# A change to a kernel

A Trainium2 kernel in raw Bass. Each change is traced through the code before it is run; then its result is given, and at the end why.

## The inputs

From the reference program:

~~~python
kernel_name = 'mk_xattn_ffn_d1_seqx_r2_80f759'
_drawn_inputs = setup_inputs
def setup_inputs(seed: int=0):
    np.random.seed(seed)
    _w = jnp.asarray
    def _rec_inputs():
        import jax
        import jax.numpy as jnp
        _rk = jax.random.key(seed)
        x = -0.000125 + 0.9999 * jax.random.normal(jax.random.fold_in(_rk, 1), (8, 100, 512), jnp.float32)
        _lenS = 100 - jax.random.randint(jax.random.fold_in(_rk, 7), (8,), 0, max(1, 100 // 4) + 1, jnp.int32)
        _lenS2 = 722 - jax.random.randint(jax.random.fold_in(_rk, 8), (8,), 0, max(1, 722 // 4) + 1, jnp.int32)
        _ctx_1024P = jax.random.normal(jax.random.fold_in(_rk, 11), (8, 16, 512), jnp.float32)
        _ctx_1024c = jax.random.dirichlet(jax.random.fold_in(_rk, 511), 0.3 * jnp.ones((16,), jnp.float32), (8, 722))
        _ctx_1024t = jnp.einsum('bsk,bkd->bsd', _ctx_1024c, _ctx_1024P)
        _ctx_1024t = _ctx_1024t * jax.lax.rsqrt(jnp.mean(jnp.square(_ctx_1024t)) + 1e-12) * 0.953939
        ctx_1024 = -1.78809e-06 + 0.0312453 * (_ctx_1024t + 0.3 * jax.random.normal(jax.random.fold_in(_rk, 611), (8, 722, 512), jnp.float32))
        return (x, ctx_1024)
    x, ctx_1024 = _rec_inputs()
    def _L0_xattn_setup():
        import jax, jax.numpy as jnp
        import numpy as np
        E, T, H, F = (16, 1024, 512, 2048)
        key = jax.random.key(seed)
        kx, k1, k2, k3 = jax.random.split(key, 4)
        s = 1.0 / np.sqrt(H)
        return {'x': jax.random.normal(kx, (E, T, H), dtype=jnp.float32), 'w1': jax.random.normal(k1, (E, F, H), dtype=jnp.float32) * s, 'v1': jax.random.normal(k2, (E, F, H), dtype=jnp.float32) * s, 'w2': jax.random.normal(k3, (E, F, H), dtype=jnp.float32) * s}
    _L0_xattn_all = _L0_xattn_setup()
    _L0_xattn_in = {k: v for k, v in _L0_xattn_all.items() if k in ()}
    del _L0_xattn_all
    def _L0_ffn_setup():
        import jax, jax.numpy as jnp
        import numpy as np
        B, S, D, F, E = (2, 1024, 512, 1024, 16)
        key = jax.random.key(seed)
        k = jax.random.split(key, 4)
        scale1 = float(np.sqrt(2.0 / D))
        scale2 = float(np.sqrt(2.0 / F))
        return {'h': jax.random.normal(k[0], (B, S, D), dtype=jnp.float32), 'router_w': jax.random.normal(k[1], (D, E), dtype=jnp.float32) * (1.0 / np.sqrt(D)), 'w1': jax.random.normal(k[2], (E, D, F), dtype=jnp.float32) * scale1, 'b1': jnp.zeros((E, F), dtype=jnp.float32), 'w2': jax.random.normal(k[3], (E, F, D), dtype=jnp.float32) * scale2, 'b2': jnp.zeros((E, D), dtype=jnp.float32)}
    _L0_ffn_all = _L0_ffn_setup()
    _L0_ffn_in = {k: v for k, v in _L0_ffn_all.items() if k in ('router_w', 'w1', 'b1', 'w2', 'b2')}
    del _L0_ffn_all
    return {'x': x, 'ctx_1024': ctx_1024, 'L0_ffn_router_w': _L0_ffn_in['router_w'], 'L0_ffn_w1': _L0_ffn_in['w1'], 'L0_ffn_b1': _L0_ffn_in['b1'], 'L0_ffn_w2': _L0_ffn_in['w2'], 'L0_ffn_b2': _L0_ffn_in['b2']}
def setup_inputs(seed=0):
    import zlib
    import numpy as np
    out = dict(_drawn_inputs(seed))
    spreads = {'L0_ffn_b1': (0.0, 0.416), 'L0_ffn_b2': (0.0, 0.407)}
    factors = {}
    for name, (base, spread) in spreads.items():
        noise = np.random.default_rng([zlib.crc32(name.encode()), seed]).standard_normal(out[name].shape)
        drawn = base * np.exp(spread * noise) if base else spread * noise
        out[name] = jnp.asarray(drawn.astype(out[name].dtype))
    for name, factor in factors.items():
        out[name] = (out[name] * factor).astype(out[name].dtype)
    return out
~~~

## The kernel

This version passes the check below. Parts that the changes do not touch are left out, as marked.

~~~python
from contextlib import ExitStack
import numpy as np
import concourse.bass as bass
from concourse import mybir
F32 = mybir.dt.float32
I32 = mybir.dt.int32
U32 = mybir.dt.uint32
ALU = mybir.AluOpType
ACT = mybir.ActivationFunctionType
AX = mybir.AxisListType
P = 128
NB, T, D, S = 8, 100, 512, 722
E, F = 16, 1024
TOK = NB * T
KD = D // P
KF = F // P
SC = -(-S // P)
CW = [min(P, S - P * c) for c in range(SC)]
HC = SC // 2
SA = HC * P
REST = CW[-1] // 16 * 16
U = 32
Q = P // U
DQ = D // Q
FQ = F // Q
CAP = TOK + U
PER = CAP // U
NCOL = E * PER
MAXU = E - 1 + -(-(TOK - E + 1) // U)
XW = DQ + 3
ROW = Q * XW
SLOTS = 4
XR = 8
AHEAD = 4
TAB = MAXU + 1 + AHEAD
EPS = 1e-5
EARLY = (0, 0, 1, 1, 1, 2, 4, 2)
C_ID, C_NH = 0, P
C_ONE = P + 1
C_TRI = C_ONE + P
C_EM = C_TRI + T
C_Q = C_EM + E
C_PAD = C_Q + 1
PADS = E // Q
C_OWN = C_PAD + PADS
C_UPTO = C_OWN + Q
C_J = C_UPTO + E * E
C_TOK = C_J + TAB
C_SEL = C_TOK + NB
C_ALL = C_SEL + P
# ... lines 51 to 66 left out
def build(nc, x, ctx_main, ctx_rest, ctxT_a, ctxT_b, router, w1, b1, w2, b2, consts, out):
    rows = nc.dram_tensor("rows", (E * CAP, ROW), F32).ap()
    tok_at = nc.dram_tensor("tok_at", (U, NCOL), U32).ap()
    tok_cells = tok_at.rearrange("t (c o) -> (t c) o", o=1)
    out_q = out.rearrange("b t (q d) -> (b t q) d", q=Q)
    with ExitStack() as stack:
        def sb(name, shape, dt=F32):
            return stack.enter_context(nc.sbuf_tensor(name, shape, dt))
        def sem(name):
            return stack.enter_context(nc.semaphore(name))
        def sems(name, n):
            return [sem(f"{name}{i}") for i in range(n)]
        W1 = sb("W1", [P, SLOTS, KD, F])
        W2 = sb("W2", [P, SLOTS, KF, D])
        con = sb("con", [P, C_ALL])
        rw = sb("rw", [P, KD, E])
        b1s = sb("b1s", [P, E, KF])
        toks = sb("toks", [T, NB], U32)
        area = sb("area", [P, 2 * (SC * D + KD * S)])
# ... lines 86 to 88 left out
                  for lo, hi in ((0, SA), (SA, S))] for h in halves]
        xs4 = sb("xs4", [P, 4, D])
        xin, xn = xs4[0:T, 0:3, :], xs4[0:T, 3, :]
        tn = sb("tn", [T, D])
        xnT = sb("xnT", [P, KD, T])
        hidT = sb("hidT", [P, SC, T])
        tT = sb("tT", [P, KD, T])
        row = sb("row", [T, 2, ROW])
        bn_x, ag_x, ve_x, rs_x = sb("bn_x", [T, 6]), sb("ag_x", [T, 2]), sb("ve_x", [T, 1]), sb("rs_x", [T, 1])
        bn_t, ag_t, ve_t, rs_t = sb("bn_t", [T, 6]), sb("ag_t", [T, 2]), sb("ve_t", [T, 1]), [
            row[:, i, :].rearrange("p (q d) -> p q d", q=Q)[:, :, DQ + 2] for i in range(2)]
        top, cand, who, gate = sb("top", [T, 1]), sb("cand", [T, E]), sb("who", [T, 1]), sb("gate", [T, 1])
        hot, hot_sum = sb("hot", [T, E]), sb("hot_sum", [T, E])
        rank_tmp, rank = sb("rank_tmp", [T, E]), sb("rank", [T, 1])
        pos = [sb(f"pos{i}", [T, 1], U32) for i in range(2)]
# ... lines 104 to 107 left out
        colof, eof = sb("colof", [1, TAB + 1], I32), sb("eof", [1, TAB], I32)
        last_but_two = sb("last_but_two", [1, 1], I32)
        warm = sb("warm", [1, 1])
# ... lines 111 to 118 left out
        xr = part(0, XR * XW).rearrange("p (r d) -> p r d", r=XR)
        cur, curT = part(0, DQ), part(0, KD * U)
        h_pre, hT = part(0, KF * U), part(0, KF * U)
        y_out = part(0, 2 * DQ).rearrange("p (r d) -> p r d", r=2)
        b2s = xs4[:, :, :].rearrange("p a d -> p (a d)").rearrange("p (e d) -> p e d", e=E)
        b2q = part(1, E * DQ)[0:Q, :]
# ... lines 125 to 128 left out
        id_out = sb("id_out", [P, NCOL], U32)
        no_tok = id_out[0:U]
        ident, neg_half = con[:, C_ID:C_ID + P], con[0:T, C_NH:C_NH + 1]
        ones, tri = con[0:T, C_ONE:C_ONE + P], con[0:T, C_TRI:C_TRI + T]
        e_low = con[0:T, C_EM:C_EM + E]
        pad_low, own = con[:, C_PAD:C_PAD + PADS], con[:, C_OWN:C_OWN + Q]
        quarter = con[:, C_Q:C_Q + 1]
# ... lines 136 to 138 left out
        sel = con[0:Q, C_SEL:C_SEL + P]
        bank = [stack.enter_context(nc.psum_tensor(f"bank{i}", [P, 512], F32)) for i in range(8)]
        p_xa, p_xb, p_xn, p_t, p_att, p_lg, p_rk, p_y = bank
        p_h, p_blk, p_b2 = p_xa, p_xn, (p_xb, p_att, p_t, p_y)
# ... lines 143 to 147 left out
        s_row, s_cell, s_id = sems("s_row", 2), sems("s_cell", 2), sem("s_id")
        s_x1ps, s_tps, s_lgps = sems("s_x1ps", 2), sem("s_tps"), sem("s_lgps")
        s_xnps, s_att, s_rkps, s_cntps = sem("s_xnps"), sem("s_att"), sem("s_rkps"), sem("s_cntps")
        s_padv, s_pad_at, s_pad, s_nothing = sem("s_padv"), sem("s_pad_at"), sems("s_pad", PADS), sem("s_nothing")
        s_no_tokv, s_toks = sem("s_no_tokv"), sem("s_toks")
        s_gelu, s_tT, s_hidT = sems("s_gelu", 2), sem("s_tT"), sems("s_hidT", 2)
        s_tanh, s_xnT = sem("s_tanh"), sem("s_xnT")
        s_bnx, s_agx, s_vex, s_rsx, s_xn = (sem(n) for n in ("s_bnx", "s_agx", "s_vex", "s_rsx", "s_xn"))
        s_bnt, s_agt, s_vet, s_rst, s_t = (sem(n) for n in ("s_bnt", "s_agt", "s_vet", "s_rst", "s_t"))
        s_x2, s_top, s_cand, s_who, s_hot = (sem(n) for n in ("s_x2", "s_top", "s_cand", "s_who", "s_hot"))
        s_mean, s_sum, s_rank, s_pos, s_bits, s_cellv, s_gate = (
            sem(n) for n in ("s_mean", "s_sum", "s_rank", "s_pos", "s_bits", "s_cellv", "s_gate"))
        s_tab, s_plan, s_idv = sem("s_tab"), sem("s_plan"), sem("s_idv")
        s_ld, s_land, s_blk = sems("s_ld", 2), sem("s_land"), sem("s_blk")
        s_conl, s_rw, s_b1 = sem("s_conl"), sem("s_rw"), sem("s_b1")
        s_empty, s_b2ps, s_b2v = sem("s_empty"), sem("s_b2ps"), sem("s_b2v")
        s_hp, s_y, s_cur, s_hT, s_hb, s_act = (sem(n) for n in ("s_hp", "s_y", "s_cur", "s_hT", "s_hb", "s_act"))
        s_next = sem("s_next")
        s_prep, s_yo, s_at_out, s_y_free = sem("s_prep"), sem("s_yo"), sem("s_at_out"), sem("s_y_free")
        s_done = sems("s_done", 2)
        s_apart_v, s_apart_p, s_apart_a, s_apart_t = (sem(f"s_apart_{n}") for n in "vpat")
        block = stack.enter_context(nc.Block())
        def units(eng):
            return eng.value_load(ends[0:1, E - 1:E], min_val=E, max_val=MAXU)
        def load_unit(eng, j, at, signal):
            col = eng.value_load(colof[0:1, bass.ds(j + 1, 1)], min_val=0, max_val=NCOL - 1)
            eng.dma_start(xr[:, at, :].rearrange("p o d -> p (o d)"),
                          rows[bass.ds(col * U, U), :].rearrange("t (q d) -> q t d", q=Q)).then_inc(signal, 16)
        @block.sync
        def _(sp):
            def load_x(b):
                sp.dma_start(xin[:, b % 3, :], x[b]).then_inc(s_x[b % 3], 16)
# ... lines 180 to 191 left out
            def load_weights(n):
                for _ in range(n):
                    load_half(*next(early_weights))
# ... lines 195 to 208 left out
            for b in range(NB):
# ... lines 210 to 219 left out
                if b + 3 < NB:
                    sp.wait_ge(s_x2, b + 1)
                    load_x(b + 3)
                if b == NB - 2:
                    sp.wait_ge(s_x1ps[1], NB - 1)
                    sp.dma_start(b2q.rearrange("q (e d) -> q e d", e=E),
                                 b2.rearrange("e (q d) -> q e d", q=Q)).then_inc(s_b2, 16)
            sp.wait_ge(s_att, NB)
            load_weights(4 * SLOTS - sum(EARLY))
            sp.wait_ge(s_plan, 1)
            with sp.Fori(1, E // SLOTS) as g:
                for s in range(SLOTS):
# ... lines 232 to 234 left out
                    first, second = (w[one].rearrange("o p k f -> (o p) k f") for w in (w1, w2))
                    sp.wait_ge(s_hp, before)
                    load_half(W1[:, s], first, s_w1[s], 0)
                    load_half(W1[:, s], first, s_w1[s], 1)
# ... lines 239 to 242 left out
        def _(pe):
            def transpose_rows(src, dst, signal):
                for k in range(KD):
                    last = nc.tensor.transpose(dst[:, T * k:T * k + T], src[:, P * k:P * k + P], ident[0:T, 0:T])
                last.then_inc(signal, 1)
            def transpose_t(b):
                for q in range(Q):
                    last = nc.tensor.transpose(p_t[:, T * q:T * q + T], tn[:, DQ * q:DQ * q + DQ],
                                               ident[0:T, 0:T])
                last.then_inc(s_tps, 1)
            def x1_products(b, part):
                pe.wait_ge(s_ctxT[b % 2][part], 16 * (b // 2) + 16)
                for c in range(HC):
                    n = CW[HC * part + c]
                    for k in range(KD):
                        last = nc.tensor.matmul((p_xa, p_xb)[part][0:n, T * c:T * c + T],
                                                ctxTs[b % 2][part][:, k, P * c:P * c + n], xnT[:, k, :],
                                                start=(k == 0), stop=(k == KD - 1))
                last.then_inc(s_x1ps[part], 1)
            def attention(b, cs):
                for c in cs:
                    last = nc.tensor.matmul(p_att[0:T, :], hidT[0:CW[c], c, :], cxs[b % 2][0:CW[c], c, :],
                                            start=(c == 0), stop=(c == SC - 1))
                    if c == SC - 1:
                        last.then_inc(s_att, 1)
            def logits(b):
                pe.wait_ge(s_tT, b + 1)
                for k in range(KD):
                    last = nc.tensor.matmul(p_lg[0:T, 0:E], tT[:, k, :], rw[:, k, :],
                                            start=(k == 0), stop=(k == KD - 1))
                last.then_inc(s_lgps, 1)
            def ranks(b):
                pe.wait_ge(s_hot, b + 1)
                pe.wait_ge(s_sum, b + 1)
                nc.tensor.matmul(p_rk[0:T, 0:E], tri, hot[:, :], start=True, stop=False)
                nc.tensor.matmul(p_rk[0:T, 0:E], ones[:, 0:T], hot_sum[:, :], start=False, stop=True).then_inc(s_rkps, 1)
            pe.wait_ge(s_con0, 16)
            pe.wait_ge(s_xn, 1)
            transpose_rows(xn, p_xn, s_xnps)
            pe.wait_ge(s_zero, 1)
            for b in range(NB):
                pe.wait_ge(s_xnT, b + 1)
                x1_products(b, 0)
                x1_products(b, 1)
                if b > 0:
                    pe.wait_ge(s_t, b)
                    transpose_t(b - 1)
                if b + 1 < NB:
                    pe.wait_ge(s_xn, b + 2)
                    transpose_rows(xn, p_xn, s_xnps)
                pe.wait_ge(s_hidT[0], b + 1)
                pe.wait_ge(s_ctx[b % 2], 48 * (b // 2) + 48)
                attention(b, [0, 1])
                if b == 1:
                    pe.wait_ge(s_rw, 16)
                if b > 0:
                    logits(b - 1)
                attention(b, [2])
                pe.wait_ge(s_hidT[1], b + 1)
                attention(b, [3, 4])
                if b > 0:
                    ranks(b - 1)
                attention(b, [5])
            pe.wait_ge(s_t, NB)
            transpose_t(NB - 1)
            logits(NB - 1)
            ranks(NB - 1)
            nc.tensor.matmul(p_lg[:, 0:E], ones, hot_sum[:, :], start=True, stop=False)
            nc.tensor.matmul(p_lg[:, 0:E], ones, hot[:, :], start=False, stop=True).then_inc(s_cntps, 1)
            pe.wait_ge(s_x2, NB)
            pe.wait_ge(s_b2, 16)
            for i, ps in enumerate(p_b2):
                last = nc.tensor.matmul(ps[:, :], sel, b2q[:, D * i:D * i + D], start=True, stop=True)
            last.then_inc(s_b2ps, 1)
            def first_layer(j, slot, loaded):
                pe.wait_ge(s_cur, j + 1)
                for k in range(KD):
                    if loaded is not None and k % 2 == 0:
                        pe.wait_ge(s_w1[slot][k // 2], loaded)
                    for q in range(Q):
                        mine = W1[:, slot, k, :].rearrange("p (c q i) -> p c q i", c=KF, q=Q)[:, :, q, :]
                        last = nc.tensor.matmul(p_h[U * q:U * q + U, 0:FQ], curT[:, U * k:U * k + U], mine,
                                                start=(k == 0), stop=(k == KD - 1), tile_position=(0, U * q))
                last.then_inc(s_hp, 1)
# ... lines 327 to 366 left out
        def _(act):
            def copy_rows(src, dst, wait, signal, b):
                act.wait_ge(wait, b + 1)
                nc.scalar.copy(dst[:, :, :], src[:, 0:KD * T].rearrange("p (k t) -> p k t", k=KD)).then_inc(signal, 1)
# ... lines 371 to 374 left out
                nc.scalar.activation(hidT[:, HC * part:HC * part + HC, :].rearrange("p c t -> p (c t)"),
                                     (p_xa, p_xb)[part][:, 0:HC * T], ACT.Gelu_apprx_tanh).then_inc(s_gelu[part], 1)
            def gate_tanh(b):
                act.wait_ge(s_top, b + 1)
                nc.scalar.activation(gate[:, :], top[:, :], ACT.Tanh, scale=0.5).then_inc(s_tanh, 1)
            act.wait_ge(s_nothing, 1)
            act.dma_start(rows[U * (NCOL - 1):U * NCOL, :], nothing[0:U, :]).then_inc(s_empty, 16)
            copy_rows(p_xn, xnT, s_xnps, s_xnT, 0)
            for b in range(NB):
# ... lines 384 to 390 left out
                    gate_tanh(b - 1)
            copy_rows(p_t, tT, s_tps, s_tT, NB - 1)
            gate_tanh(NB - 1)
            for i in range(2):
                act.wait_ge(s_row[i], 16 * (NB // 2))
            act.wait_ge(s_empty, 16)
            act.wait_ge(s_pad[0], 16)
            act.dma_start(xr[:, 0, :], rows[0:U, :].rearrange("t (q d) -> q t d", q=Q)).then_inc(s_ld[0], 16)
            act.wait_ge(s_b2ps, 1)
            for i, ps in enumerate(p_b2):
                last = nc.scalar.copy(b2s[:, Q * i:Q * i + Q, :].rearrange("p e d -> p (e d)"), ps[:, :])
            last.then_inc(s_b2v, 1)
            nc.scalar.activation(warm[:, :], con[0:1, 0:1], ACT.Gelu)
            for i in range(1, PADS):
                act.wait_ge(s_pad[i], 16)
            act.wait_ge(s_plan, 1)
            load_unit(act, 1, slice(1, 2), s_ld[1])
            for i in range(2):
                act.wait_ge(s_cell[i], 16 * (NB // 2))
            act.wait_ge(s_no_tok, 16)
            act.dma_start(id_out[:, :], tok_at.unsqueeze(0).to_broadcast([Q, U, NCOL])).then_inc(s_id, 16)
            for r in range(2):
                act.wait_ge(s_ld[r], 16)
                act.sem_inc(s_land, 1)
                load_unit(act, 2 + r, slice(2 + r, 3 + r), s_ld[r])
            act.sem_inc(s_act, 1)
            act.wait_ge(s_tab, 13)
            n = units(act)
            pairs = act.snap((n + 1) // 2)
            with act.Fori(0, pairs) as i:
                for r in range(2):
                    j = 2 * i + r
                    act.wait_ge(s_y, j + 1)
                    act.wait_ge(s_hb, j + 1)
                    nc.scalar.activation(hT, h_pre, ACT.Gelu).then_inc(s_act, 1)
                    act.wait_ge(s_ld[r], 16 * i + 32)
                    act.sem_inc(s_land, 1)
                    load_unit(act, j + AHEAD, bass.ds((j + AHEAD) % XR, 1), s_ld[r])
            for r in range(2):
                act.wait_ge(s_ld[r], 16 * pairs + 32)
                act.sem_inc(s_apart_a, 1)
        @block.vector
        def _(dve):
            def apart():
                dve.sem_inc(s_apart_v, 1)
            def norm(b, src, bn, ag, ve, rs, s_bn, s_ag, s_ve, s_rs, dst, signal):
                nc.vector.bn_stats(bn[:, :], src).then_inc(s_bn, 1)
                dve.wait_ge(s_bn, b + 1)
                nc.vector.bn_aggr(ag[:, :], bn[:, :]).then_inc(s_ag, 1)
                dve.wait_ge(s_ag, b + 1)
                nc.vector.tensor_scalar(ve[:, :], ag[:, 1:2], EPS, None, ALU.add).then_inc(s_ve, 1)
                dve.wait_ge(s_rs, b + 1)
                nc.vector.tensor_scalar(dst, src, ag[:, 0:1], rs[:, 0:1], ALU.subtract, ALU.mult).then_inc(signal, 1)
            def norm_x(b):
                dve.wait_ge(s_x[b % 3], 16 * (b // 3) + 16)
                if b > 0:
                    dve.wait_ge(s_xnps, b)
                norm(b, xin[:, b % 3, :], bn_x, ag_x, ve_x, rs_x, s_bnx, s_agx, s_vex, s_rsx, xn[:, :], s_xn)
            def hidden(b, part):
                dve.wait_ge(s_gelu[part], b + 1)
                h = hidT[:, HC * part:HC * part + HC, :].rearrange("p c t -> p (c t)")
                nc.vector.tensor_tensor(h, h, (p_xa, p_xb)[part][:, 0:HC * T], ALU.mult).then_inc(s_hidT[part], 1)
            def residual(b):
                dve.wait_ge(s_att, b + 1)
                if b > 1:
                    dve.wait_ge(s_row[b % 2], 16 * (b // 2))
                quarters = row[:, b % 2, :].rearrange("p (q d) -> p q d", q=Q)
                xs = quarters[:, :, 0:DQ]
                nc.vector.tensor_tensor(xs, xin[:, b % 3, :].rearrange("p (q d) -> p q d", q=Q),
                                        p_att[0:T, :].rearrange("p (q d) -> p q d", q=Q), ALU.add).then_inc(s_x2, 1)
                dve.wait_ge(s_x2, b + 1)
                if b > 0:
                    dve.wait_ge(s_tps, b)
                norm(b, xs, bn_t, ag_t, ve_t, rs_t[b % 2], s_bnt, s_agt, s_vet, s_rst,
                     tn[:, :].rearrange("p (q d) -> p q d", q=Q), s_t)
                nc.vector.tensor_copy(quarters[:, :, DQ + 1], ag_t[:, 0:1].to_broadcast([T, Q])).then_inc(s_mean, 1)
            def route(b):
                if b == 0:
                    dve.wait_ge(s_conl, 16)
                dve.wait_ge(s_lgps, b + 1)
                nc.vector.tensor_reduce(top[:, :], p_lg[0:T, 0:E], AX.X, ALU.max).then_inc(s_top, 1)
                dve.wait_ge(s_top, b + 1)
                nc.vector.scalar_tensor_tensor(out=cand[:, :], in0=p_lg[0:T, 0:E], scalar=top[:, 0:1], in1=e_low,
                                               op0=ALU.is_ge, op1=ALU.mult).then_inc(s_cand, 1)
                dve.wait_ge(s_cand, b + 1)
                nc.vector.tensor_reduce(who[:, :], cand[:, :], AX.X, ALU.min).then_inc(s_who, 1)
                dve.wait_ge(s_who, b + 1)
                nc.vector.tensor_scalar(hot[:, :], e_low, who[:, 0:1], None, ALU.is_equal).then_inc(s_hot, 1)
            def place(b):
                dve.wait_ge(s_rkps, b + 1)
                nc.vector.tensor_tensor_reduce(rank_tmp[:, :], p_rk[0:T, 0:E], hot[:, :], 1.0, 0.0,
                                               ALU.mult, ALU.add, rank[:, :]).then_inc(s_rank, 1)
                if b + 1 < NB:
                    nc.vector.tensor_tensor(hot_sum[:, :], hot_sum[:, :], hot[:, :], ALU.add).then_inc(s_sum, 1)
                dve.wait_ge(s_tanh, b + 1)
                gates = row[:, b % 2, :].rearrange("p (q d) -> p q d", q=Q)[:, :, DQ]
                nc.vector.tensor_scalar(gates, gate[:, 0:1].to_broadcast([T, Q]), 0.5, 0.5, ALU.mult, ALU.add
                                        ).then_inc(s_gate, 1)
                dve.wait_ge(s_rank, b + 1)
                nc.vector.tensor_scalar(pos[b % 2][:, :], rank[:, :], who[:, 0:1], float(E * CAP), ALU.add, ALU.add
                                        ).then_inc(s_pos, 1)
                dve.wait_ge(s_pos, b + 1)
                nc.vector.tensor_scalar(pos_hi[:, :], pos[b % 2][:, :], 5, None, ALU.logical_shift_right)
                nc.vector.tensor_scalar(pos_lo[:, :], pos[b % 2][:, :], U - 1, None, ALU.bitwise_and
                                        ).then_inc(s_bits, 1)
                dve.wait_ge(s_bits, b + 1)
                if b > 1:
                    dve.wait_ge(s_cell[b % 2], 16 * (b // 2))
                nc.vector.scalar_tensor_tensor(out=cell[b % 2][:, :], in0=pos_lo[:, :], scalar=float(NCOL),
                                               in1=pos_hi[:, :], op0=ALU.mult, op1=ALU.add).then_inc(s_cellv, 1)
# ... lines 501 to 509 left out
                    route(b - 1)
                    place(b - 1)
                residual(b)
            route(NB - 1)
            place(NB - 1)
            dve.wait_ge(s_cntps, 1)
            nc.vector.tensor_tensor(pad_of, p_lg[:, 0:E].rearrange("p (i r) -> p i r", r=Q),
                                    own.unsqueeze(1).to_broadcast([P, PADS, Q]), ALU.mult).then_inc(s_padv, 1)
            dve.wait_ge(s_padv, 1)
            nc.vector.tensor_reduce(pad_n, pad_of, AX.X, ALU.add).then_inc(s_padv, 1)
            dve.wait_ge(s_padv, 2)
            nc.vector.tensor_tensor(pad_at[:, :], pad_n, pad_low, ALU.add).then_inc(s_pad_at, 1)
# ... lines 522 to 550 left out
            def place_of(j):
                at = bass.ds(j % XR, 1) if not isinstance(j, int) else slice(j % XR, j % XR + 1)
                return xr[:, at, :].rearrange("p o d -> p (o d)")
            def next_tokens(j):
                dve.wait_ge(s_land, j + 1)
                if not (isinstance(j, int) and j == 0):
                    apart()
                    dve.wait_ge(s_blk, j)
                apart()
                mine = place_of(j)
                nc.vector.tensor_scalar(cur, mine[:, 0:DQ], mine[:, DQ + 1:DQ + 2], mine[:, DQ + 2:XW],
                                        ALU.subtract, ALU.mult).then_inc(s_next, 1)
            def tokens(j):
                dve.wait_ge(s_blk, j + 1)
                nc.vector.tensor_copy(curT, p_blk[:, 0:P]).then_inc(s_cur, 1)
# ... lines 566 to 569 left out
            def biases(j):
                e = bass.ds(dve.value_load(eof[0:1, bass.ds(j, 1)], min_val=0, max_val=E - 1), 1)
                bias = b1s[:, e, :].rearrange("p o c -> p (o c)").rearrange("p (b a) -> p a b", b=Q)
                view = h_pre.rearrange("p (a b t) -> p a b t", a=2, b=Q)
                dve.wait_ge(s_hT, j + 1)
                nc.vector.tensor_tensor(view, view, bias.unsqueeze(3).to_broadcast([P, 2, Q, U]), ALU.add
                                        ).then_inc(s_hb, 1)
                mine = place_of(j)
                bias = b2s[:, e, :].rearrange("p o d -> p (o d)")
                nc.vector.scalar_tensor_tensor(out=mine[:, 0:DQ], in0=bias, scalar=mine[:, DQ:DQ + 1],
                                               in1=mine[:, 0:DQ], op0=ALU.mult, op1=ALU.add).then_inc(s_prep, 1)
            def finish(j):
                mine = place_of(j)
                at = bass.ds(dve.snap((j + odd) % 2), 1)
                dve.wait_ge(s_prep, j + 1)
                dve.wait_ge(s_y_free, j + odd + 1)
                dve.wait_ge(s_y, j + 2)
                apart()
                nc.vector.scalar_tensor_tensor(out=y_out[:, at, :].rearrange("p o d -> p (o d)"), in0=p_y[:, 0:DQ],
                                               scalar=mine[:, DQ:DQ + 1], in1=mine[:, 0:DQ],
                                               op0=ALU.mult, op1=ALU.add).then_inc(s_yo, 1)
            dve.wait_ge(s_tab, 13)
            n = units(dve)
            odd = dve.snap(n % 2)
            last = dve.value_load(last_but_two[0:1, 0:1], min_val=E - 3, max_val=MAXU - 3)
            next_tokens(0)
            tokens(0)
            next_tokens(1)
            dve.wait_ge(s_b1, 16)
            dve.wait_ge(s_b2v, 1)
            hidden_units(0)
            tokens(1)
# ... lines 602 to 615 left out
            biases(last + 2)
            finish(last + 1)
            finish(last + 2)
            dve.sem_inc(s_hb, 1)
        @block.gpsimd
        def _(pool):
            def apart():
                pool.sem_inc(s_apart_p, 1)
            def inverse_root(b, ve, rs, s_ve, s_rs):
                pool.wait_ge(s_ve, b + 1)
                nc.gpsimd.tensor_tensor(rs, ve, neg_half.to_broadcast(list(rs.shape)), ALU.pow).then_inc(s_rs, 1)
            def scatter_rows(b):
                pool.wait_ge(s_t, b + 1)
                pool.wait_ge(s_mean, b + 1)
                pool.wait_ge(s_gate, b + 1)
                pool.wait_ge(s_pos, b + 1)
                nc.gpsimd.indirect_dma_start(rows, bass.IndirectOffsetOnAxis(ap=pos[b % 2][:, :], axis=0),
                                             row[:, b % 2, :], None, bounds_check=last_row, oob_is_err=False
                                             ).then_inc(s_row[b % 2], 16)
            def scatter_tokens(b):
                if b == 0:
                    pool.wait_ge(s_no_tok, 16)
                    pool.wait_ge(s_toks, 1)
                pool.wait_ge(s_cellv, b + 1)
                nc.gpsimd.indirect_dma_start(tok_cells, bass.IndirectOffsetOnAxis(ap=cell[b % 2][:, :], axis=0),
                                             toks[:, b:b + 1], None, bounds_check=last_row, oob_is_err=False
                                             ).then_inc(s_cell[b % 2], 16)
# ... lines 643 to 646 left out
            nc.gpsimd.memset(nothing[:, :], 0.0).then_inc(s_nothing, 1)
            pool.wait_ge(s_conl, 16)
            nc.gpsimd.tensor_copy(toks[:, :], tok_no).then_inc(s_toks, 1)
            for b in range(NB):
                if b + 1 < NB:
                    inverse_root(b + 1, ve_x[:, :], rs_x[:, :], s_vex, s_rsx)
                inverse_root(b, ve_t[:, 0:1].to_broadcast([T, Q]), rs_t[b % 2], s_vet, s_rst)
                if b > 0:
                    scatter_rows(b - 1)
                    scatter_tokens(b - 1)
            scatter_rows(NB - 1)
            pool.wait_ge(s_pad_at, 1)
            pool.wait_ge(s_nothing, 1)
            for i in range(PADS):
                apart()
                nc.gpsimd.indirect_dma_start(rows, bass.IndirectOffsetOnAxis(ap=pad_at[:, i:i + 1], axis=0),
                                             nothing[:, :], None, bounds_check=last_row, oob_is_err=False
                                             ).then_inc(s_pad[i], 16)
                if i == 0:
                    scatter_tokens(NB - 1)
            pool.wait_ge(s_id, 16)
            nc.gpsimd.tensor_scalar(id_out[:, :], id_out[:, :], float(Q), quarter, ALU.mult, ALU.add
                                    ).then_inc(s_idv, 1)
            pool.wait_ge(s_plan, 1)
            pool.wait_ge(s_idv, 1)
            n = units(pool)
            odd, even = pool.snap(n % 2), pool.snap((n + 1) % 2)
            def scatter_out(p, i, r):
                col = pool.value_load(colof[0:1, bass.ds(p + even, 1)], min_val=0, max_val=NCOL - 1)
                if i is not None:
                    pool.wait_ge(s_done[r], 16 * i)
                    apart()
                nc.gpsimd.tensor_copy(at_out[r][:, :], id_out[:, bass.ds(col, 1)]).then_inc(s_at_out, 1)
                pool.sem_inc(s_y_free, 1)
                pool.wait_ge(s_at_out, p + 1)
                pool.wait_ge(s_yo, p + 2 + even)
                apart()
                nc.gpsimd.indirect_dma_start(out_q, bass.IndirectOffsetOnAxis(ap=at_out[r][:, :], axis=0),
                                             y_out[:, r, :], None, bounds_check=last_out, oob_is_err=False
                                             ).then_inc(s_done[r], 16)
            scatter_out(0, None, 0)
            scatter_out(1, None, 1)
            with pool.Fori(1, (n + odd) // 2) as i:
                scatter_out(2 * i, i, 0)
                scatter_out(2 * i + 1, i, 1)
            for r in range(2):
                pool.wait_ge(s_done[r], 16 * ((n + odd) // 2))
                apart()
def kernel(x, ctx_1024, L0_ffn_router_w, L0_ffn_w1, L0_ffn_b1, L0_ffn_w2, L0_ffn_b2):
    import concourse.bacc as bacc
    from concourse.bass_utils import run_bass_kernel_spmd
    def laid(a, shape, order):
        return np.ascontiguousarray(np.transpose(np.reshape(np.asarray(a), shape), order))
    ctx = np.asarray(ctx_1024)
    full = P * (SC - 1)
    arrays = {
        "x": np.ascontiguousarray(x),
        "ctx_main": laid(ctx[:, 0:full], (NB, SC - 1, P, D), (0, 2, 1, 3)),
        "ctx_rest": np.ascontiguousarray(ctx[:, full:S]),
        "ctxT_a": laid(ctx[:, 0:SA], (NB, SA, KD, P), (0, 3, 2, 1)),
        "ctxT_b": laid(ctx[:, SA:S], (NB, S - SA, KD, P), (0, 3, 2, 1)),
        "router": laid(L0_ffn_router_w, (KD, P, E), (1, 0, 2)),
        "w1": laid(L0_ffn_w1, (E, KD, P, F), (0, 2, 1, 3)),
        "b1": laid(L0_ffn_b1, (E, 2, 4, P), (3, 0, 2, 1)).reshape(P, E, KF),
        "w2": laid(L0_ffn_w2, (E, KF, P, D), (0, 2, 1, 3)),
        "b2": np.ascontiguousarray(L0_ffn_b2),
        "consts": shape_constants(),
    }
    nc = bacc.Bacc("TRN2", target_bir_lowering=False, num_devices=1)
    args = [nc.dram_tensor(f"in_{n}", a.shape, mybir.dt.from_np(a.dtype), kind="ExternalInput").ap()
            for n, a in arrays.items()]
    out = nc.dram_tensor("out", (NB, T, D), F32, kind="ExternalOutput").ap()
    build(nc, *args, out)
    r = run_bass_kernel_spmd(nc, [{f"in_{n}": a for n, a in arrays.items()}], core_ids=[0])
    return r.results[0]["out"]
~~~

## The check

Each version is built for the chip and then run in the instruction-level simulator with its race detector on. The run must end, and the outputs must be finite and agree with the reference within bounds. A version can fail by a data race, a semaphore race, a deadlock, NaN or inf, wrong values, a read of memory that it has not written, or a refusal by the build. The simulator fills memory that was never written with NaN and refuses most reads of bytes that still belong to an earlier tile.

## Change 1, to the kernel above

~~~diff
--- before.py
+++ after.py
@@ -79,7 +79,7 @@
         W1 = sb("W1", [P, SLOTS, KD, F])
         W2 = sb("W2", [P, SLOTS, KF, D])
         con = sb("con", [P, C_ALL])
-        rw = sb("rw", [P, KD, E])
+        rw, rwc = sb("rw", [P, KD, E]), sb("rwc", [P, KD, E])
         b1s = sb("b1s", [P, E, KF])
         toks = sb("toks", [T, NB], U32)
         area = sb("area", [P, 2 * (SC * D + KD * S)])
@@ -89,7 +89,6 @@
                   for lo, hi in ((0, SA), (SA, S))] for h in halves]
         xs4 = sb("xs4", [P, 4, D])
         xin, xn = xs4[0:T, 0:3, :], xs4[0:T, 3, :]
-        tn = sb("tn", [T, D])
         xnT = sb("xnT", [P, KD, T])
         hidT = sb("hidT", [P, SC, T])
         tT = sb("tT", [P, KD, T])
@@ -97,6 +96,7 @@
         bn_x, ag_x, ve_x, rs_x = sb("bn_x", [T, 6]), sb("ag_x", [T, 2]), sb("ve_x", [T, 1]), sb("rs_x", [T, 1])
         bn_t, ag_t, ve_t, rs_t = sb("bn_t", [T, 6]), sb("ag_t", [T, 2]), sb("ve_t", [T, 1]), [
             row[:, i, :].rearrange("p (q d) -> p q d", q=Q)[:, :, DQ + 2] for i in range(2)]
+        top_s = sb("top_s", [T, 1])
         top, cand, who, gate = sb("top", [T, 1]), sb("cand", [T, E]), sb("who", [T, 1]), sb("gate", [T, 1])
         hot, hot_sum = sb("hot", [T, E]), sb("hot_sum", [T, E])
         rank_tmp, rank = sb("rank_tmp", [T, E]), sb("rank", [T, 1])
@@ -129,6 +129,7 @@
         id_out = sb("id_out", [P, NCOL], U32)
         no_tok = id_out[0:U]
         ident, neg_half = con[:, C_ID:C_ID + P], con[0:T, C_NH:C_NH + 1]
+        ones_f = con[:, C_ONE:C_ONE + P]
         ones, tri = con[0:T, C_ONE:C_ONE + P], con[0:T, C_TRI:C_TRI + T]
         e_low = con[0:T, C_EM:C_EM + E]
         pad_low, own = con[:, C_PAD:C_PAD + PADS], con[:, C_OWN:C_OWN + Q]
@@ -153,12 +154,13 @@
         s_gelu, s_tT, s_hidT = sems("s_gelu", 2), sem("s_tT"), sems("s_hidT", 2)
         s_tanh, s_xnT = sem("s_tanh"), sem("s_xnT")
         s_bnx, s_agx, s_vex, s_rsx, s_xn = (sem(n) for n in ("s_bnx", "s_agx", "s_vex", "s_rsx", "s_xn"))
-        s_bnt, s_agt, s_vet, s_rst, s_t = (sem(n) for n in ("s_bnt", "s_agt", "s_vet", "s_rst", "s_t"))
+        s_bnt, s_agt, s_vet, s_rst = (sem(n) for n in ("s_bnt", "s_agt", "s_vet", "s_rst"))
+        s_rsum, s_rwc, s_tops = sem("s_rsum"), sem("s_rwc"), sem("s_tops")
         s_x2, s_top, s_cand, s_who, s_hot = (sem(n) for n in ("s_x2", "s_top", "s_cand", "s_who", "s_hot"))
         s_mean, s_sum, s_rank, s_pos, s_bits, s_cellv, s_gate = (
             sem(n) for n in ("s_mean", "s_sum", "s_rank", "s_pos", "s_bits", "s_cellv", "s_gate"))
         s_tab, s_plan, s_idv = sem("s_tab"), sem("s_plan"), sem("s_idv")
-        s_ld, s_land, s_blk = sems("s_ld", 2), sem("s_land"), sem("s_blk")
+        s_pre, s_ld, s_land, s_blk = sems("s_pre", AHEAD), sems("s_ld", 2), sem("s_land"), sem("s_blk")
         s_conl, s_rw, s_b1 = sem("s_conl"), sem("s_rw"), sem("s_b1")
         s_empty, s_b2ps, s_b2v = sem("s_empty"), sem("s_b2ps"), sem("s_b2v")
         s_hp, s_y, s_cur, s_hT, s_hb, s_act = (sem(n) for n in ("s_hp", "s_y", "s_cur", "s_hT", "s_hb", "s_act"))
@@ -225,7 +227,9 @@
                     sp.dma_start(b2q.rearrange("q (e d) -> q e d", e=E),
                                  b2.rearrange("e (q d) -> q e d", q=Q)).then_inc(s_b2, 16)
             sp.wait_ge(s_att, NB)
-            load_weights(4 * SLOTS - sum(EARLY))
+            load_weights(2)
+            sp.wait_ge(s_land, AHEAD)
+            load_weights(4 * SLOTS - sum(EARLY) - 2)
             sp.wait_ge(s_plan, 1)
             with sp.Fori(1, E // SLOTS) as g:
                 for s in range(SLOTS):
@@ -245,9 +249,10 @@
                 for k in range(KD):
                     last = nc.tensor.transpose(dst[:, T * k:T * k + T], src[:, P * k:P * k + P], ident[0:T, 0:T])
                 last.then_inc(signal, 1)
-            def transpose_t(b):
+            def transpose_x2(b):
+                pe.wait_ge(s_x2, b + 1)
                 for q in range(Q):
-                    last = nc.tensor.transpose(p_t[:, T * q:T * q + T], tn[:, DQ * q:DQ * q + DQ],
+                    last = nc.tensor.transpose(p_t[:, T * q:T * q + T], row[:, b % 2, XW * q:XW * q + DQ],
                                                ident[0:T, 0:T])
                 last.then_inc(s_tps, 1)
             def x1_products(b, part):
@@ -268,7 +273,7 @@
             def logits(b):
                 pe.wait_ge(s_tT, b + 1)
                 for k in range(KD):
-                    last = nc.tensor.matmul(p_lg[0:T, 0:E], tT[:, k, :], rw[:, k, :],
+                    last = nc.tensor.matmul(p_lg[0:T, 0:E], tT[:, k, :], rwc[:, k, :],
                                             start=(k == 0), stop=(k == KD - 1))
                 last.then_inc(s_lgps, 1)
             def ranks(b):
@@ -285,26 +290,30 @@
                 x1_products(b, 0)
                 x1_products(b, 1)
                 if b > 0:
-                    pe.wait_ge(s_t, b)
-                    transpose_t(b - 1)
-                if b + 1 < NB:
-                    pe.wait_ge(s_xn, b + 2)
-                    transpose_rows(xn, p_xn, s_xnps)
+                    transpose_x2(b - 1)
                 pe.wait_ge(s_hidT[0], b + 1)
                 pe.wait_ge(s_ctx[b % 2], 48 * (b // 2) + 48)
                 attention(b, [0, 1])
                 if b == 1:
-                    pe.wait_ge(s_rw, 16)
+                    pe.wait_ge(s_rwc, 1)
                 if b > 0:
                     logits(b - 1)
                 attention(b, [2])
+                if b + 1 < NB:
+                    pe.wait_ge(s_xn, b + 2)
+                    transpose_rows(xn, p_xn, s_xnps)
                 pe.wait_ge(s_hidT[1], b + 1)
                 attention(b, [3, 4])
                 if b > 0:
                     ranks(b - 1)
                 attention(b, [5])
-            pe.wait_ge(s_t, NB)
-            transpose_t(NB - 1)
+                if b == 0:
+                    pe.wait_ge(s_rw, 16)
+                    pe.wait_ge(s_conl, 16)
+                    for k in range(KD):
+                        last = nc.tensor.matmul(p_lg[:, 0:E], ones_f, rw[:, k, :], start=(k == 0), stop=(k == KD - 1))
+                    last.then_inc(s_rsum, 1)
+            transpose_x2(NB - 1)
             logits(NB - 1)
             ranks(NB - 1)
             nc.tensor.matmul(p_lg[:, 0:E], ones, hot_sum[:, :], start=True, stop=False)
@@ -312,8 +321,7 @@
             pe.wait_ge(s_x2, NB)
             pe.wait_ge(s_b2, 16)
             for i, ps in enumerate(p_b2):
-                last = nc.tensor.matmul(ps[:, :], sel, b2q[:, D * i:D * i + D], start=True, stop=True)
-            last.then_inc(s_b2ps, 1)
+                nc.tensor.matmul(ps[:, :], sel, b2q[:, D * i:D * i + D], start=True, stop=True).then_inc(s_b2ps, 1)
             def first_layer(j, slot, loaded):
                 pe.wait_ge(s_cur, j + 1)
                 for k in range(KD):
@@ -375,8 +383,8 @@
                 nc.scalar.activation(hidT[:, HC * part:HC * part + HC, :].rearrange("p c t -> p (c t)"),
                                      (p_xa, p_xb)[part][:, 0:HC * T], ACT.Gelu_apprx_tanh).then_inc(s_gelu[part], 1)
             def gate_tanh(b):
-                act.wait_ge(s_top, b + 1)
-                nc.scalar.activation(gate[:, :], top[:, :], ACT.Tanh, scale=0.5).then_inc(s_tanh, 1)
+                act.wait_ge(s_tops, b + 1)
+                nc.scalar.activation(gate[:, :], top_s[:, :], ACT.Tanh, scale=0.5).then_inc(s_tanh, 1)
             act.wait_ge(s_nothing, 1)
             act.dma_start(rows[U * (NCOL - 1):U * NCOL, :], nothing[0:U, :]).then_inc(s_empty, 16)
             copy_rows(p_xn, xnT, s_xnps, s_xnT, 0)
@@ -391,61 +399,52 @@
                     gate_tanh(b - 1)
             copy_rows(p_t, tT, s_tps, s_tT, NB - 1)
             gate_tanh(NB - 1)
+            nc.scalar.activation(warm[:, :], con[0:1, 0:1], ACT.Gelu)
             for i in range(2):
                 act.wait_ge(s_row[i], 16 * (NB // 2))
             act.wait_ge(s_empty, 16)
             act.wait_ge(s_pad[0], 16)
-            act.dma_start(xr[:, 0, :], rows[0:U, :].rearrange("t (q d) -> q t d", q=Q)).then_inc(s_ld[0], 16)
-            act.wait_ge(s_b2ps, 1)
-            for i, ps in enumerate(p_b2):
-                last = nc.scalar.copy(b2s[:, Q * i:Q * i + Q, :].rearrange("p e d -> p (e d)"), ps[:, :])
-            last.then_inc(s_b2v, 1)
-            nc.scalar.activation(warm[:, :], con[0:1, 0:1], ACT.Gelu)
+            act.dma_start(xr[:, 0, :], rows[0:U, :].rearrange("t (q d) -> q t d", q=Q)).then_inc(s_pre[0], 16)
             for i in range(1, PADS):
                 act.wait_ge(s_pad[i], 16)
             act.wait_ge(s_plan, 1)
-            load_unit(act, 1, slice(1, 2), s_ld[1])
+            load_unit(act, 1, slice(1, 2), s_pre[1])
+            act.wait_ge(s_pre[0], 16)
+            act.sem_inc(s_land, 1)
+            for j in range(2, AHEAD):
+                load_unit(act, j, slice(j, j + 1), s_pre[j])
             for i in range(2):
                 act.wait_ge(s_cell[i], 16 * (NB // 2))
             act.wait_ge(s_no_tok, 16)
             act.dma_start(id_out[:, :], tok_at.unsqueeze(0).to_broadcast([Q, U, NCOL])).then_inc(s_id, 16)
-            for r in range(2):
-                act.wait_ge(s_ld[r], 16)
+            for j in range(1, AHEAD):
+                act.wait_ge(s_pre[j], 16)
                 act.sem_inc(s_land, 1)
-                load_unit(act, 2 + r, slice(2 + r, 3 + r), s_ld[r])
             act.sem_inc(s_act, 1)
             act.wait_ge(s_tab, 13)
             n = units(act)
-            pairs = act.snap((n + 1) // 2)
-            with act.Fori(0, pairs) as i:
-                for r in range(2):
-                    j = 2 * i + r
-                    act.wait_ge(s_y, j + 1)
-                    act.wait_ge(s_hb, j + 1)
-                    nc.scalar.activation(hT, h_pre, ACT.Gelu).then_inc(s_act, 1)
-                    act.wait_ge(s_ld[r], 16 * i + 32)
-                    act.sem_inc(s_land, 1)
-                    load_unit(act, j + AHEAD, bass.ds((j + AHEAD) % XR, 1), s_ld[r])
-            for r in range(2):
-                act.wait_ge(s_ld[r], 16 * pairs + 32)
-                act.sem_inc(s_apart_a, 1)
+            with act.Fori(0, n) as j:
+                act.wait_ge(s_y, j + 1)
+                act.wait_ge(s_hb, j + 1)
+                nc.scalar.activation(hT, h_pre, ACT.Gelu).then_inc(s_act, 1)
         @block.vector
         def _(dve):
             def apart():
                 dve.sem_inc(s_apart_v, 1)
-            def norm(b, src, bn, ag, ve, rs, s_bn, s_ag, s_ve, s_rs, dst, signal):
+            def moments(b, src, bn, ag, ve, s_bn, s_ag, s_ve):
                 nc.vector.bn_stats(bn[:, :], src).then_inc(s_bn, 1)
                 dve.wait_ge(s_bn, b + 1)
                 nc.vector.bn_aggr(ag[:, :], bn[:, :]).then_inc(s_ag, 1)
                 dve.wait_ge(s_ag, b + 1)
                 nc.vector.tensor_scalar(ve[:, :], ag[:, 1:2], EPS, None, ALU.add).then_inc(s_ve, 1)
-                dve.wait_ge(s_rs, b + 1)
-                nc.vector.tensor_scalar(dst, src, ag[:, 0:1], rs[:, 0:1], ALU.subtract, ALU.mult).then_inc(signal, 1)
             def norm_x(b):
                 dve.wait_ge(s_x[b % 3], 16 * (b // 3) + 16)
                 if b > 0:
                     dve.wait_ge(s_xnps, b)
-                norm(b, xin[:, b % 3, :], bn_x, ag_x, ve_x, rs_x, s_bnx, s_agx, s_vex, s_rsx, xn[:, :], s_xn)
+                moments(b, xin[:, b % 3, :], bn_x, ag_x, ve_x, s_bnx, s_agx, s_vex)
+                dve.wait_ge(s_rsx, b + 1)
+                nc.vector.tensor_scalar(xn[:, :], xin[:, b % 3, :], ag_x[:, 0:1], rs_x[:, 0:1], ALU.subtract, ALU.mult
+                                        ).then_inc(s_xn, 1)
             def hidden(b, part):
                 dve.wait_ge(s_gelu[part], b + 1)
                 h = hidT[:, HC * part:HC * part + HC, :].rearrange("p c t -> p (c t)")
@@ -459,10 +458,7 @@
                 nc.vector.tensor_tensor(xs, xin[:, b % 3, :].rearrange("p (q d) -> p q d", q=Q),
                                         p_att[0:T, :].rearrange("p (q d) -> p q d", q=Q), ALU.add).then_inc(s_x2, 1)
                 dve.wait_ge(s_x2, b + 1)
-                if b > 0:
-                    dve.wait_ge(s_tps, b)
-                norm(b, xs, bn_t, ag_t, ve_t, rs_t[b % 2], s_bnt, s_agt, s_vet, s_rst,
-                     tn[:, :].rearrange("p (q d) -> p q d", q=Q), s_t)
+                moments(b, xs, bn_t, ag_t, ve_t, s_bnt, s_agt, s_vet)
                 nc.vector.tensor_copy(quarters[:, :, DQ + 1], ag_t[:, 0:1].to_broadcast([T, Q])).then_inc(s_mean, 1)
             def route(b):
                 if b == 0:
@@ -476,6 +472,8 @@
                 nc.vector.tensor_reduce(who[:, :], cand[:, :], AX.X, ALU.min).then_inc(s_who, 1)
                 dve.wait_ge(s_who, b + 1)
                 nc.vector.tensor_scalar(hot[:, :], e_low, who[:, 0:1], None, ALU.is_equal).then_inc(s_hot, 1)
+                dve.wait_ge(s_rst, b + 1)
+                nc.vector.tensor_scalar(top_s[:, :], top[:, :], rs_t[b % 2][:, 0:1], None, ALU.mult).then_inc(s_tops, 1)
             def place(b):
                 dve.wait_ge(s_rkps, b + 1)
                 nc.vector.tensor_tensor_reduce(rank_tmp[:, :], p_rk[0:T, 0:E], hot[:, :], 1.0, 0.0,
@@ -510,6 +508,11 @@
                     route(b - 1)
                     place(b - 1)
                 residual(b)
+                if b == 0:
+                    dve.wait_ge(s_rsum, 1)
+                    nc.vector.scalar_tensor_tensor(out=rwc[:, :, :], in0=p_lg[:, 0:E].unsqueeze(1).to_broadcast([P, KD, E]),
+                                                   scalar=-1.0 / D, in1=rw[:, :, :], op0=ALU.mult, op1=ALU.add
+                                                   ).then_inc(s_rwc, 1)
             route(NB - 1)
             place(NB - 1)
             dve.wait_ge(s_cntps, 1)
@@ -580,17 +583,20 @@
                                                in1=mine[:, 0:DQ], op0=ALU.mult, op1=ALU.add).then_inc(s_prep, 1)
             def finish(j):
                 mine = place_of(j)
-                at = bass.ds(dve.snap((j + odd) % 2), 1)
+                at = bass.ds(dve.snap(j % 2), 1)
                 dve.wait_ge(s_prep, j + 1)
-                dve.wait_ge(s_y_free, j + odd + 1)
+                dve.wait_ge(s_y_free, j + 1)
                 dve.wait_ge(s_y, j + 2)
                 apart()
                 nc.vector.scalar_tensor_tensor(out=y_out[:, at, :].rearrange("p o d -> p (o d)"), in0=p_y[:, 0:DQ],
                                                scalar=mine[:, DQ:DQ + 1], in1=mine[:, 0:DQ],
                                                op0=ALU.mult, op1=ALU.add).then_inc(s_yo, 1)
+            dve.wait_ge(s_xnps, NB)
+            for i, ps in enumerate(p_b2):
+                dve.wait_ge(s_b2ps, i + 1)
+                last = nc.vector.tensor_copy(b2s[:, Q * i:Q * i + Q, :].rearrange("p e d -> p (e d)"), ps[:, :])
+            last.then_inc(s_b2v, 1)
             dve.wait_ge(s_tab, 13)
-            n = units(dve)
-            odd = dve.snap(n % 2)
             last = dve.value_load(last_but_two[0:1, 0:1], min_val=E - 3, max_val=MAXU - 3)
             next_tokens(0)
             tokens(0)
@@ -616,7 +622,7 @@
             biases(last + 2)
             finish(last + 1)
             finish(last + 2)
-            dve.sem_inc(s_hb, 1)
+            dve.sem_inc(s_yo, 1)
         @block.gpsimd
         def _(pool):
             def apart():
@@ -625,7 +631,7 @@
                 pool.wait_ge(s_ve, b + 1)
                 nc.gpsimd.tensor_tensor(rs, ve, neg_half.to_broadcast(list(rs.shape)), ALU.pow).then_inc(s_rs, 1)
             def scatter_rows(b):
-                pool.wait_ge(s_t, b + 1)
+                pool.wait_ge(s_x2, b + 1)
                 pool.wait_ge(s_mean, b + 1)
                 pool.wait_ge(s_gate, b + 1)
                 pool.wait_ge(s_pos, b + 1)
@@ -650,10 +656,10 @@
             for b in range(NB):
                 if b + 1 < NB:
                     inverse_root(b + 1, ve_x[:, :], rs_x[:, :], s_vex, s_rsx)
-                inverse_root(b, ve_t[:, 0:1].to_broadcast([T, Q]), rs_t[b % 2], s_vet, s_rst)
                 if b > 0:
                     scatter_rows(b - 1)
                     scatter_tokens(b - 1)
+                inverse_root(b, ve_t[:, 0:1].to_broadcast([T, Q]), rs_t[b % 2], s_vet, s_rst)
             scatter_rows(NB - 1)
             pool.wait_ge(s_pad_at, 1)
             pool.wait_ge(s_nothing, 1)
@@ -670,27 +676,40 @@
             pool.wait_ge(s_plan, 1)
             pool.wait_ge(s_idv, 1)
             n = units(pool)
-            odd, even = pool.snap(n % 2), pool.snap((n + 1) % 2)
-            def scatter_out(p, i, r):
-                col = pool.value_load(colof[0:1, bass.ds(p + even, 1)], min_val=0, max_val=NCOL - 1)
+            for i in range(2):
+                pool.wait_ge(s_row[i], 16 * (NB // 2))
+                apart()
+            for i in range(PADS):
+                pool.wait_ge(s_pad[i], 16)
+                apart()
+            pool.wait_ge(s_empty, 16)
+            def unit(j, i, r):
+                load_unit(pool, j + AHEAD, bass.ds((j + AHEAD) % XR, 1), s_ld[r])
+                col = pool.value_load(colof[0:1, bass.ds(j + 1, 1)], min_val=0, max_val=NCOL - 1)
                 if i is not None:
                     pool.wait_ge(s_done[r], 16 * i)
                     apart()
                 nc.gpsimd.tensor_copy(at_out[r][:, :], id_out[:, bass.ds(col, 1)]).then_inc(s_at_out, 1)
                 pool.sem_inc(s_y_free, 1)
-                pool.wait_ge(s_at_out, p + 1)
-                pool.wait_ge(s_yo, p + 2 + even)
+                if i is not None or r > 0:
+                    pool.wait_ge(s_ld[1 - r], 16 if i is None else 16 * i + 16 * r)
+                    pool.sem_inc(s_land, 1)
+                pool.wait_ge(s_at_out, j + 1)
+                pool.wait_ge(s_yo, j + 3)
                 apart()
                 nc.gpsimd.indirect_dma_start(out_q, bass.IndirectOffsetOnAxis(ap=at_out[r][:, :], axis=0),
                                              y_out[:, r, :], None, bounds_check=last_out, oob_is_err=False
                                              ).then_inc(s_done[r], 16)
-            scatter_out(0, None, 0)
-            scatter_out(1, None, 1)
-            with pool.Fori(1, (n + odd) // 2) as i:
-                scatter_out(2 * i, i, 0)
-                scatter_out(2 * i + 1, i, 1)
+            unit(0, None, 0)
+            unit(1, None, 1)
+            pairs = pool.snap((n + 1) // 2)
+            with pool.Fori(1, pairs) as i:
+                unit(2 * i, i, 0)
+                unit(2 * i + 1, i, 1)
             for r in range(2):
-                pool.wait_ge(s_done[r], 16 * ((n + odd) // 2))
+                pool.wait_ge(s_ld[r], 16 * pairs)
+                apart()
+                pool.wait_ge(s_done[r], 16 * pairs)
                 apart()
 def kernel(x, ctx_1024, L0_ffn_router_w, L0_ffn_w1, L0_ffn_b1, L0_ffn_w2, L0_ffn_b2):
     import concourse.bacc as bacc
~~~

### Trace

1. The diff, hunk by hunk.
   - Adds `rwc` [P, KD, E], `top_s` [T, 1] and the view `ones_f` of all 128 partitions of `con`. Drops `tn`.
   - Semaphores: drops `s_t`. Adds `s_rsum`, `s_rwc`, `s_tops` and four `s_pre`.
   - SP: splits the last early weight loads around `sp.wait_ge(s_land, AHEAD)`.
   - PE: transposes raw `row` quarters into `p_t`; logits use `rwc`; `xn` is transposed later; a column-sum product goes into `p_lg` at b=0; one `s_b2ps` increment per bank.
   - ACT: `gate_tanh` reads `top_s`; `warm` moves; units 0..3 load on `s_pre`; the b2 copies leave; the loop runs n trips.
   - DVE: `moments`, `top_s`, `rwc`, b2 copies into `b2s`, `finish` without `odd`, and a final `sem_inc(s_yo, 1)` in place of `s_hb`.
   - Pool: `inverse_root` of t comes after the scatters; `unit` loads j+4, increments `s_land` and scatters out; the end waits change.

2. Router arithmetic. Is an argmax over unnormalised rows the same? `rwc = rw - colsum/512` gives x2·rwc = (x2 - mean)·rw. The omitted factor rs is positive, so `is_ge` against the maximum picks the same expert. `top_s = top * rs` restores the value for Tanh. `ones_f` needs ones in partitions 100..127 as well. `shape_constants` is left out, but the old final count `p_lg[:, 0:E]` used only `ones` rows 0..99, so the printed lines do not settle it. The column sum must cover 128 partitions.

3. `rwc` and `p_lg`. PE waits `s_rw` and `s_conl`, writes `p_lg` and increments `s_rsum`. DVE waits `s_rsum` and writes `rwc` with one PSUM input and one SBUF input, which is legal. At b=1 PE waits `s_rwc` 1 before `logits(0)` writes `p_lg`. Bank and data are both ordered. The SP line that loads `rw` is left out.

4. PE order at b=1: transpose_x2(0), attention 0-1, logits(0), attention 2, then `xn`. `logits(0)` needs the ACT copy of `p_t`. Would ACT already be waiting for `s_xnps`? ACT's loop lines are left out. The old PE order, t before xn, makes no demand that settles it, so no finding is taken from there.

5. Pool order against DVE. `route(b-1)` waits `s_rst` b, given by `inverse_root(b-1)` of t at the end of Pool's previous trip. At b=1: Pool trip 0 does x-root 1 and t-root 0; route(0) gets its value. Pool trip 1 does x-root 2, scatter_rows(0) (gate from place(0)), then t-root 1. For b=7: scatter 6, then root 7, then route(7). No cycle.

6. `s_t` is gone; who orders rs in `row` before the row scatter? `s_gate` b+1 follows `dve.wait_ge(s_tanh, b + 1)`, which follows `s_tops`, which follows `dve.wait_ge(s_rst, b + 1)`. That chain covers rs. `ve_t` is rewritten in residual(b) after route(b-1) waited `s_rst` b. `top_s` is rewritten in route(b) after place(b-1) waited `s_tanh` b. All three hold.

7. Row reuse. PE reads `row[(b-1)%2]` columns 0..127 of each quarter. residual(b+1) rewrites them after route(b-1) waited `s_lgps`, which follows `s_tT` and `s_tps`. The mean goes to column 129 and rs to 130 of each 131-wide quarter, so their concurrent writes touch different bytes.

8. b2 copies. PE waits `s_x2` 8 and `s_b2` before the four products. DVE waits `s_xnps` 8 (last read of `xn`) and `s_b2ps` i+1 per bank. Matmuls complete in program order, so count i+1 names product i. `p_y` is written by the second layer only after a gelu that needs `s_hb`, and DVE passes `s_b2v` before that. Closed.

9. Preloads and `s_land`. ACT increments 1 after `s_pre[0]`, then three more: 4. SP's wait for 4 needs no weight that SP still holds: 13+2 halves issued, one left. Pool increments first in unit 1, after `s_yo` ≥ 3, i.e. after finish(0), which needs ACT's first gelu, issued after its four increments. Two writers, but ordered.

10. Pool units. Unit j loads j+4 into slot (j+4)%8, whose old holder j-4 is finished because unit j-1 waited `s_yo` ≥ j+2. `s_ld`: j=1 waits `s_ld[0]` 16; j=2 (i=1, r=0) waits `s_ld[1]` 16; j=3 waits `s_ld[0]` 32. Each is the full count of the load issued one unit before, with no second load in flight on that semaphore. DVE's token 4 needs `s_land` 5, given in unit 1 after finish(0). The DVE loop body is left out, but next_tokens(j+2) needs only finish(j-2).

11. Last trips. With n odd, pairs = (n+1)/2 and unit n is a dummy: colof index n+1, and the furthest load index is MAXU+5 = 45 in a table of 46. ACT now makes exactly n trips, so the old extra `s_hb` is not needed.

12. Counts on `s_yo`. The old wait was `p + 2 + even`; for unit j = p - odd that is j+3, with one increment per finish. So two increments exist before finish(0). The new wait `pool.wait_ge(s_yo, j + 3)` keeps this, and the dummy needs n+3 = 2 + n + 1, the reason for the final `sem_inc`. The total fits.

13. Does that total also keep order? The tail is `finish(last + 2)`, whose vector instruction carries `.then_inc(s_yo, 1)`, immediately followed by `dve.sem_inc(s_yo, 1)`. No wait stands between them. The Trainium skill, on PSUM and sequencer instructions, says that a semaphore op runs on the sequencer, which waits only until earlier instructions are dispatched, so its increment is no completion signal.

14. By hand, n = 30: finishes 0..28 bring `s_yo` to 31. finish(29) is dispatched and still running; the bare increment makes 32. Pool in unit 29 waits for 29+3 = 32, passes, and scatters `y_out[:, 1]`, which finish(29) is still writing. So the wait for finish(n-1) can be met by either increment, for even or odd n.

15. Was the removed `s_hb` increment equally loose? It followed the two finishes; finish(last+2) waits `s_y` n+1, which needs gelu n-1, which had waited `s_hb` n. That increment was ordered behind the biases' own one. The new one has no such chain. `s_y_free` does not help: it was raised before the Pool wait.

16. Weighing. Routing, the moved waits, row reuse, b2 copies and load counts close on printed lines; the ACT order and the ones in partitions 100..127 stay unseen. The only fault in the printed code is the tail: an engine-attached and a sequencer increment of `s_yo`, unordered, with a Pool wait between their totals. It is present on every run, with a data race on `y_out` as its consequence. The forecast is a semaphore race, with some doubt whether the simulator treats the bare increment as following the vector write.

Verdict before the run: it fails with a semaphore race (chance of passing: 32 in 100).

### Result

The version failed with a semaphore race.

~~~text
SemaphoreRace: Pool (I-2666) waits for semaphore $207 s_yo >= 33, which can be met by DVE (I-2385) (incremented it to 33) and also by DVE (I-2386) (incremented it to 34): on hardware the wait may pass after either.
~~~

## Trying a fix

Steps 13 and 14 found this. With n = 31, Pool I-2666 in unit 30 waits for 33; DVE I-2385 is `finish(last + 2)`, I-2386 the bare `sem_inc` added by the change. The repair must order that increment behind the finish; no printed count needs altering.

~~~diff
--- before.py
+++ after.py
@@ -623,4 +623,5 @@
             finish(last + 1)
             finish(last + 2)
+            dve.wait_ge(s_yo, last + 5)
             dve.sem_inc(s_yo, 1)
         @block.gpsimd
~~~

`last` is n - 3, so `last + 5` is n + 2, the total after finish(n-1) over the base of two. The bare increment then follows every counted one, and the dummy unit still gets n + 3. A base other than two, set in left-out lines, would deadlock or leave the race, but 33 and 34 fit n = 31. A fault hidden behind this one remains possible, chiefly in the Pool loads or the final waits. Chance of passing: 85 in 100.

The patched version passed the check.

The pass confirms that `dve.wait_ge(s_yo, last + 5)` removes the reported race in the simulator; the patched version was not run on a chip. It cures the fault: the bare increment follows the last `finish`. No part of the change is given up, and nothing printed follows on the Vector engine that could have overlapped. That `last` is n - 3, that the base is two and that n is 31 were inferences over left-out lines.

## Why change 1 failed

For a wait for at least a count, another increment is safe when it is ordered after the wait, or after the increments that the wait counted. The bare one was neither, by the code's order and the Trainium skill's PSUM page. A chip can be harmed: Pool could scatter `y_out[:, 0]` while finish 30 still writes it (not run).

The first kernel had no bare `s_yo` increment after its last `finish`; its dummy unit came first.

The trace in hindsight. The forecast before the run was right, for the right cause. Steps 12 to 14 decided it.

Step 9, "13+2 halves issued, one left", is false: `sum(EARLY)` is 11, so 11+2 = 13 are issued and 3 remain.

Step 11, "the furthest load index is MAXU+5 = 45", is false: MAXU is 40 and the last unit, dummy included, is 39, so the index is 39+4+1 = 44, inside 46.

Steps 2, 4, 8, 10, 12 and 15 leaned partly on left-out lines. The patched version's pass settles the doubts about `ones_f` and the ACT order for the simulator only.

To carry over. When a bare `sem_inc` is added right after an instruction that increments the same semaphore, check whether another engine waits for a count that the bare increment could reach in place of the instruction's own. If so, hold the bare increment until the instruction's own increment has arrived, or until that waiter has passed.
